# First raw-Bass version of the four-layer graph residual-norm kernel: five hand-synchronised engine streams, split float32r adjacency products, fused Chebyshev layer

A Trainium2 kernel in raw Bass, reviewed for correctness before it was run.

## The reference

~~~python
import numpy as np
import jax
import jax.numpy as jnp
def _softmax(x, axis=-1):
    return jax.nn.softmax(x, axis=axis)
def _gelu(x):
    return jax.nn.gelu(x, approximate=True)
def _silu(x):
    return jax.nn.silu(x)
def _sigmoid(x):
    return jax.nn.sigmoid(x)
def _layernorm(x, axis=-1, eps=1e-05):
    m = jnp.mean(x, axis=axis, keepdims=True)
    v = jnp.var(x, axis=axis, keepdims=True)
    return (x - m) / jnp.sqrt(v + eps)
def _scatter_add(tgt, idx, src, axis=0):
    return tgt.at[idx].add(src)
def _segment_sum(src, seg, n):
    return jax.ops.segment_sum(src, seg, n)
kernel_name = 'mk_adj_resnorm_d4_adj_r2_fe28ea'
def setup_inputs(seed: int=0):
    np.random.seed(seed)
    _w = jnp.asarray
    def _rec_inputs():
        import jax
        import jax.numpy as jnp
        _gk = jax.random.key(seed)
        x = -0.0005207 + 1.001 * jax.random.normal(jax.random.fold_in(_gk, 1), (16, 512, 64), jnp.float32)
        _w = (1.0 + jnp.arange(512, dtype=jnp.float32)) ** (-0.5)
        _w = _w / _w.mean()
        _pij = jnp.clip(0.03125 * _w[:, None] * _w[None, :], 0.0, 1.0)
        _a = jax.random.uniform(jax.random.fold_in(_gk, 2), (16, 512, 512)) < _pij
        _a = jnp.logical_or(_a, jnp.eye(512, dtype=bool))
        _af = _a.astype(jnp.float32)
        _af = _af * jax.random.uniform(jax.random.fold_in(_gk, 3), (16, 512, 512), jnp.float32, 0.05, 1)
        adj = _af
        return (x, adj)
    x, adj = _rec_inputs()
    def _L0_gnn_setup():
        import jax, jax.numpy as jnp
        import numpy as np
        key = jax.random.key(seed)
        k1, k2 = jax.random.split(key)
        B, N, D = (8, 2048, 64)
        x = jax.random.normal(k1, (B, N, D), dtype=jnp.float32)
        A = jax.random.uniform(k2, (B, N, N), dtype=jnp.float32)
        return {'x': x, 'A': A}
    _L0_gnn_all = _L0_gnn_setup()
    _L0_gnn_in = {k: v for k, v in _L0_gnn_all.items() if k in ()}
    del _L0_gnn_all
    def _L1_gnn_setup():
        import jax, jax.numpy as jnp
        import numpy as np
        B, N, F_IN, F_OUT = (32, 1024, 64, 64)
        key = jax.random.key(seed)
        k1, k2, k3 = jax.random.split(key, 3)
        vertices = jax.random.normal(k1, (B, N, F_IN), dtype=jnp.float32)
        g_mat = jax.random.uniform(k2, (B, N, N), dtype=jnp.float32)
        W = jax.random.normal(k3, (F_OUT, F_IN), dtype=jnp.float32) * (1.0 / np.sqrt(F_IN))
        return {'vertices': vertices, 'g_mat': g_mat, 'W': W}
    _L1_gnn_all = _L1_gnn_setup()
    _L1_gnn_in = {k: v for k, v in _L1_gnn_all.items() if k in ('W',)}
    del _L1_gnn_all
    def _L2_gnn_setup():
        import jax, jax.numpy as jnp
        import numpy as np
        K_ORDERS = 4
        def _cheb_forward(inputs, graph, weight, bias):
            B, N, C = inputs.shape
            eye = jnp.eye(N, dtype=graph.dtype)
            d = jnp.sum(graph, axis=-1) ** (-0.5)
            L = eye[None] - d[:, :, None] * graph * d[:, None, :]
            polys = [jnp.broadcast_to(eye, (B, N, N)), L]
            for _ in range(2, K_ORDERS):
                polys.append(2.0 * jnp.matmul(L, polys[-1]) - polys[-2])
            mul_L = jnp.stack(polys[:K_ORDERS], axis=0)
            prop = jnp.einsum('kbnm,bmc->kbnc', mul_L, inputs)
            out = jnp.einsum('kbnc,kcd->bnd', prop, weight[:, 0])
            return out + bias
        key = jax.random.key(seed)
        k1, k2, k3 = jax.random.split(key, 3)
        B, N, C, D = (8, 512, 64, 64)
        inputs = jax.random.normal(k1, (B, N, C), dtype=jnp.float32)
        graph = jax.random.uniform(k2, (B, N, N), dtype=jnp.float32)
        weight = jax.random.normal(k3, (K_ORDERS, 1, C, D), dtype=jnp.float32) * (2.0 / (C + D)) ** 0.5
        bias = jnp.zeros((1, 1, D), dtype=jnp.float32)
        return {'inputs': inputs, 'graph': graph, 'weight': weight, 'bias': bias}
    _L2_gnn_all = _L2_gnn_setup()
    _L2_gnn_in = {k: v for k, v in _L2_gnn_all.items() if k in ('weight', 'bias')}
    del _L2_gnn_all
    def _L3_gnn_setup():
        import jax, jax.numpy as jnp
        import numpy as np
        B, L, F = (8, 2048, 64)
        key = jax.random.key(seed)
        k1, k2, k3, k4 = jax.random.split(key, 4)
        text = jax.random.normal(k1, (B, L, F), dtype=jnp.float32)
        adj = jax.random.uniform(k2, (B, L, L), dtype=jnp.float32)
        weight = jax.random.normal(k3, (F, F), dtype=jnp.float32) * (1.0 / np.sqrt(F))
        bias = jax.random.normal(k4, (F,), dtype=jnp.float32) * 0.01
        return {'text': text, 'adj': adj, 'weight': weight, 'bias': bias}
    _L3_gnn_all = _L3_gnn_setup()
    _L3_gnn_in = {k: v for k, v in _L3_gnn_all.items() if k in ('weight', 'bias')}
    del _L3_gnn_all
    return {'x': x, 'adj': adj, 'L1_gnn_W': _L1_gnn_in['W'], 'L2_gnn_weight': _L2_gnn_in['weight'], 'L2_gnn_bias': _L2_gnn_in['bias'], 'L3_gnn_weight': _L3_gnn_in['weight'], 'L3_gnn_bias': _L3_gnn_in['bias']}
def reference(x, adj, L1_gnn_W, L2_gnn_weight, L2_gnn_bias, L3_gnn_weight, L3_gnn_bias):
    import jax
    import jax.numpy as jnp
    def _L0_gnn_ref(x, A):
        import jax, jax.numpy as jnp
        import numpy as np
        deg = jnp.clip(jnp.sum(A, axis=2, keepdims=True), 1.0, None)
        A_norm = A / deg
        messages = jnp.matmul(A_norm, x)
        return messages
    def _L1_gnn_ref(vertices, g_mat, W):
        import jax, jax.numpy as jnp
        import numpy as np
        B, N, F_IN, F_OUT = (32, 1024, 64, 64)
        agg = jnp.einsum('bnm,bmf->bnf', g_mat, vertices)
        out = jnp.einsum('bnf,of->bno', agg, W)
        return out
    def _L2_gnn_ref(inputs, graph, weight, bias):
        import jax, jax.numpy as jnp
        import numpy as np
        K_ORDERS = 4
        def _cheb_forward(inputs, graph, weight, bias):
            B, N, C = inputs.shape
            eye = jnp.eye(N, dtype=graph.dtype)
            d = jnp.sum(graph, axis=-1) ** (-0.5)
            L = eye[None] - d[:, :, None] * graph * d[:, None, :]
            polys = [jnp.broadcast_to(eye, (B, N, N)), L]
            for _ in range(2, K_ORDERS):
                polys.append(2.0 * jnp.matmul(L, polys[-1]) - polys[-2])
            mul_L = jnp.stack(polys[:K_ORDERS], axis=0)
            prop = jnp.einsum('kbnm,bmc->kbnc', mul_L, inputs)
            out = jnp.einsum('kbnc,kcd->bnd', prop, weight[:, 0])
            return out + bias
        return _cheb_forward(inputs, graph, weight, bias)
    def _L3_gnn_ref(text, adj, weight, bias):
        import jax, jax.numpy as jnp
        import numpy as np
        B, L, F = (8, 2048, 64)
        hidden = jnp.einsum('blf,fo->blo', text, weight)
        out = jnp.einsum('bij,bjo->bio', adj, hidden)
        return out + bias
    x = _layernorm(x + _L0_gnn_ref(x, adj), axis=-1)
    x = _layernorm(x + _L1_gnn_ref(x, adj, L1_gnn_W), axis=-1)
    x = _layernorm(x + _L2_gnn_ref(x, adj, L2_gnn_weight, L2_gnn_bias), axis=-1)
    x = _layernorm(x + _L3_gnn_ref(x, adj, L3_gnn_weight, L3_gnn_bias), axis=-1)
    return x
_drawn_inputs = setup_inputs
def setup_inputs(seed=0):
    import zlib
    import numpy as np
    out = dict(_drawn_inputs(seed))
    spreads = {'L2_gnn_bias': (0.0, 0.1)}
    factors = {'L3_gnn_bias': 8.0}
    for name, (base, spread) in spreads.items():
        noise = np.random.default_rng([zlib.crc32(name.encode()), seed]).standard_normal(out[name].shape)
        drawn = base * np.exp(spread * noise) if base else spread * noise
        out[name] = jnp.asarray(drawn.astype(out[name].dtype))
    for name, factor in factors.items():
        out[name] = (out[name] * factor).astype(out[name].dtype)
    return out
~~~

## The kernel

A first version; none has passed the check yet.

The kernel processes the sixteen graphs in four groups of four slots, pipelining seven stages across the tensor, scalar, vector and Pool engines with hand-written semaphores. Each adjacency block is transposed on chip once per group and split into a rounded float32r part and a remainder. Each feature operand is split the same way, so the large products run in float32r and keep close to fp32 accuracy. The weights and biases are centred in setup, so each layer norm needs only a sum of squares. The Chebyshev polynomial becomes three adjacency products plus one transposed `x/d` term, all accumulated in one PSUM bank per graph. The next group's adjacency is transposed and summed during the current group.

~~~python
import concourse.bass as bass
from concourse import mybir
from contextlib import ExitStack
F32 = mybir.dt.float32
F32R = mybir.dt.float32r
BF16 = mybir.dt.bfloat16
ALU = mybir.AluOpType
ACT = mybir.ActivationFunctionType
AX = mybir.AxisListType
SLOTS = 4
EPS = 1e-5
MEAN, LINEAR, CHEB0, XT, CHEB1, CHEB2, CONV = range(7)
STAGES = 7
NORMS = {MEAN: 0, LINEAR: 1, CHEB2: 2, CONV: 3}
OPERANDS = {MEAN: 0, LINEAR: 1, CHEB0: 2, CHEB1: 3, CHEB2: 4, CONV: 5}
FEEDS = {MEAN: LINEAR, LINEAR: CHEB0, CHEB0: CHEB1, CHEB1: CHEB2, CHEB2: CONV}
PARTS = {MEAN: 0, CHEB0: 1, CHEB1: 2, CHEB2: 3}
JOB_STAGES = (MEAN, LINEAR, CHEB0, CHEB1)
def resnorm_kernel(nc, x, adj, w1, w2, b2, w3, b3, out):
    graphs, nodes, feat = x.shape
    P = 128
    tiles = nodes // P
    jobs = SLOTS * tiles
    groups = graphs // SLOTS
    steps = STAGES * SLOTS
    wide = 2 * feat
    assert wide == P and graphs % SLOTS == 0
    a_view = adj.rearrange("b (t p) m -> b p t m", p=P)
    x_view = x.rearrange("b (t p) f -> b p t f", p=P)
    out_view = out.rearrange("b (t p) f -> b p t f", p=P)
    ctx = ExitStack()
    with ctx:
        def sb(name, shape, dt=F32):
            return ctx.enter_context(nc.sbuf_tensor(name, shape, dt))
        def sem(name):
            return ctx.enter_context(nc.semaphore(name))
        a_rows = [sb(f"a_rows{g}", [P, tiles, nodes]) for g in range(SLOTS)]
        at_hi = sb("at_hi", [P, 2, SLOTS, tiles, nodes], F32R)
        at_lo = sb("at_lo", [P, 2, SLOTS, tiles, nodes], F32R)
        centred = [sb(f"centred{g}", [P, tiles, feat]) for g in range(SLOTS)]
        xf = [sb(f"xf{g}", [P, tiles, feat]) for g in range(SLOTS)]
        xb = [sb(f"xb{g}", [P, tiles, feat]) for g in range(SLOTS)]
        x_over_d = [sb(f"x_over_d{g}", [P, tiles, feat]) for g in range(SLOTS)]
        dx = [sb(f"dx{g}", [P, tiles, feat]) for g in range(SLOTS)]
        operand = [sb(f"operand{g}", [P, tiles, wide], F32R) for g in range(SLOTS)]
        y = [sb(f"y{r}", [P, tiles, feat]) for r in range(2)]
        part = sb("part", [P, tiles, feat])
        square = sb("square", [P, tiles, feat])
        pt_sb = [sb(f"pt_sb{r}", [P, nodes]) for r in range(2)]
        summed = sb("summed", [P, nodes], BF16)
        cols = SLOTS * tiles
        rowsum = sb("rowsum", [P, cols])
        clipped = sb("clipped", [P, cols])
        inv_deg = sb("inv_deg", [P, cols])
        inv_sum = sb("inv_sum", [P, cols])
        d = sb("d", [P, cols])
        inv_d = sb("inv_d", [P, cols])
        feat_sum = sb("feat_sum", [P, cols])
        sumsq = sb("sumsq", [P, cols])
        var_eps = sb("var_eps", [P, cols])
        rstd = sb("rstd", [P, cols])
        minus_half = sb("minus_half", [P, cols])
        ident = sb("ident", [P, P])
        fold_m = {s: sb(f"fold_m{s}", [P, wide]) for s in OPERANDS}
        fold_v0 = sb("fold_v0", [P, wide])
        w1_rows = sb("w1_rows", [feat, wide])
        w2_sb = sb("w2_sb", [P, 4, feat])
        b2_sb = sb("b2_sb", [P, 1, feat])
        b3_sb = sb("b3_sb", [P, 1, feat])
        w_sum = sb("w_sum", [P, 8])
        w_tmp = sb("w_tmp", [P, 2, feat])
        pt = [ctx.enter_context(nc.psum_tensor(f"pt{r}", [P, nodes], F32)) for r in range(2)]
        turned = [ctx.enter_context(nc.psum_tensor(f"turned{r}", [P, nodes], F32)) for r in range(2)]
        folded = [ctx.enter_context(nc.psum_tensor(f"folded{g}", [P, tiles, wide], F32))
                  for g in range(SLOTS)]
        a_loaded = [sem(f"a_loaded{g}") for g in range(SLOTS)]
        x_loaded = [sem(f"x_loaded{g}") for g in range(SLOTS)]
        stored = [sem(f"stored{g}") for g in range(SLOTS)]
        weights_loaded = sem("weights_loaded")
        turned_done = sem("turned_done")
        product_done = sem("product_done")
        fold_done = sem("fold_done")
        w1_turned = sem("w1_turned")
        at_hi_done = sem("at_hi_done")
        rows_summed = sem("rows_summed")
        pt_copied = sem("pt_copied")
        squared = sem("squared")
        hi_done = sem("hi_done")
        at_lo_done = sem("at_lo_done")
        feat_summed = sem("feat_summed")
        centred_done = sem("centred_done")
        part_done = sem("part_done")
        y_done = sem("y_done")
        cheb_done = sem("cheb_done")
        sumsq_done = sem("sumsq_done")
        norm_done = sem("norm_done")
        dx_done = sem("dx_done")
        lo_done = sem("lo_done")
        clip_done = sem("clip_done")
        stats_done = sem("stats_done")
        setup_done = sem("setup_done")
        ident_started = sem("ident_started")
        ident_done = sem("ident_done")
        var_done = sem("var_done")
        rstd_done = sem("rstd_done")
        biased_done = sem("biased_done")
        over_d_done = sem("over_d_done")
        d_done = sem("d_done")
        inv_d_done = sem("inv_d_done")
        def step_count(i, s, g):
            return i * steps + s * SLOTS + g + 1
        def norm_count(i, s, g):
            return i * (len(NORMS) * SLOTS) + NORMS[s] * SLOTS + g + 1
        def operand_count(i, s, g):
            return i * (len(OPERANDS) * SLOTS) + OPERANDS[s] * SLOTS + g + 1
        def part_count(i, s, g):
            return i * (len(PARTS) * SLOTS) + PARTS[s] * SLOTS + g + 1
        def cheb_count(i, s, g):
            return i * (2 * SLOTS) + (s == CHEB1) * SLOTS + g + 1
        def biased_count(i, s, g):
            return i * (2 * SLOTS) + (s == CHEB2) * SLOTS + g + 1
        def slot_count(i, g):
            return i * SLOTS + g + 1
        def job_count(i, job):
            return i * jobs + job + 1
        def cols_of(t, g):
            return t[:, g * tiles:(g + 1) * tiles]
        def by_row(t, g):
            return cols_of(t, g).unsqueeze(2).broadcast_to([P, tiles, feat])
        def stage_slot(n):
            return n // SLOTS, n % SLOTS
        def job_at(n):
            s, g = stage_slot(n)
            if s not in JOB_STAGES:
                return None
            return JOB_STAGES.index(s) * SLOTS + g
        EYE_V = {CHEB0: 0, CHEB1: 1, CHEB2: 2}
        SETUP_STEPS = 24
        block = ctx.enter_context(nc.Block())
        @block.sync
        def _(sp):
            def load_a(p, g):
                sp.dma_start(a_rows[g][:, :, :], a_view[p * SLOTS + g]).then_inc(a_loaded[g], 16)
            def load_x(p, g):
                sp.dma_start(centred[g][:, :, :], x_view[p * SLOTS + g]).then_inc(x_loaded[g], 16)
            def reload_a(p):
                for g in range(SLOTS):
                    sp.wait_ge(turned_done, job_count(p - 1, g * tiles + tiles - 1))
                    sp.wait_ge(rows_summed, job_count(p - 1, g * tiles + tiles - 1))
                    load_a(p, g)
            def reload_x(p):
                for g in range(SLOTS):
                    sp.wait_ge(y_done, norm_count(p - 1, MEAN, g))
                    load_x(p, g)
            def store(i):
                for g in range(SLOTS):
                    sp.wait_ge(norm_done, norm_count(i, CONV, g))
                    sp.dma_start(out_view[i * SLOTS + g], xf[g][:, :, :]).then_inc(stored[g], 16)
            for g in range(SLOTS):
                load_a(0, g)
                load_x(0, g)
            reload_a(1)
            with sp.Fori(0, groups - 2) as i:
                reload_x(i + 1)
                reload_a(i + 2)
                store(i)
            reload_x(groups - 1)
            store(groups - 2)
            store(groups - 1)
            for g in range(SLOTS):
                sp.wait_ge(stored[g], 16 * groups)
        @block.tensor
        def _(pe):
            def turn(p, job):
                g, c = job // tiles, job % tiles
                if c == 0:
                    pe.wait_ge(a_loaded[g], 16 * p + 16)
                if not (isinstance(p, int) and p == 0 and job < 2):
                    pe.wait_ge(at_lo_done, job_count(p, job) - 2)
                for t in range(tiles):
                    last = nc.tensor.transpose(turned[job % 2][:, t * P:(t + 1) * P],
                                               a_rows[g][:, t, c * P:(c + 1) * P], ident[:, :])
                last.then_inc(turned_done, 1)
            def product(i, s, g):
                r = g % 2
                if s != MEAN or g >= 2:
                    pe.wait_ge(pt_copied, step_count(i, s, g) - 2)
                if s == XT:
                    pe.wait_ge(over_d_done, slot_count(i, g))
                    for u in range(tiles // 2):
                        last = nc.tensor.transpose(pt[r][:, u * P:(u + 1) * P],
                                                   x_over_d[g][:, 2 * u:2 * u + 2, :], ident[:, :])
                    last.then_inc(product_done, 1)
                    return
                if s == MEAN:
                    pe.wait_ge(at_lo_done, job_count(i, g * tiles + tiles - 1))
                pe.wait_ge(lo_done, operand_count(i, s, g))
                for c in range(tiles):
                    for a in (at_hi, at_lo):
                        last = nc.tensor.matmul(pt[r][:, :], operand[g][:, c, :], a[:, i % 2, g, c, :],
                                                start=(c == 0 and a is at_hi),
                                                stop=(c == tiles - 1 and a is at_lo))
                last.then_inc(product_done, 1)
            def fold(i, s, g):
                r = g % 2
                pe.wait_ge(pt_copied, step_count(i, s, g))
                if s == MEAN:
                    pe.wait_ge(y_done, i * (len(NORMS) * SLOTS))
                if s == XT:
                    pe.wait_ge(part_done, part_count(i, CHEB0, g))
                    for u in range(tiles // 2):
                        last = nc.tensor.matmul(folded[g][:, 2 * u:2 * u + 2, feat:wide],
                                                pt_sb[r][:, u * P:(u + 1) * P], fold_v0[:, :],
                                                start=False, stop=False, skip_group_check=True)
                    last.then_inc(fold_done, 1)
                    return
                for t in range(tiles):
                    last = nc.tensor.matmul(folded[g][:, t, :], pt_sb[r][:, t * P:(t + 1) * P],
                                            fold_m[s][:, :],
                                            start=(t == 0 and s not in (CHEB1, CHEB2)),
                                            stop=(t == tiles - 1), skip_group_check=True)
                last.then_inc(fold_done, 1)
            pe.wait_ge(ident_done, 1)
            pe.wait_ge(weights_loaded, 16 * 8)
            nc.tensor.transpose(pt[0][:, 0:feat], w1_rows[:, :], ident[0:feat, 0:feat]).then_inc(w1_turned, 1)
            for job in range(jobs):
                turn(0, job)
            pe.wait_ge(setup_done, SETUP_STEPS)
            def group(i, last_group):
                for n in range(steps):
                    s, g = stage_slot(n)
                    product(i, s, g)
                    if job_at(n) is not None and not last_group:
                        turn(i + 1, job_at(n))
                    if n > 0:
                        fold(i, *stage_slot(n - 1))
                fold(i, *stage_slot(steps - 1))
            with pe.Fori(0, groups - 1) as i:
                group(i, False)
            group(groups - 1, True)
        @block.scalar
        def _(act):
            act.dma_start(w1_rows[:, 0:feat], w1).then_inc(weights_loaded, 16)
            act.dma_start(w1_rows[:, feat:wide], w1).then_inc(weights_loaded, 16)
            for half in (0, feat):
                act.dma_start(w2_sb[half:half + feat, :, :],
                              w2.rearrange("k o c d -> c (k o) d")).then_inc(weights_loaded, 16)
                act.dma_start(fold_m[CONV][half:half + feat, 0:feat], w3).then_inc(weights_loaded, 16)
            act.dma_start(b2_sb[:, 0, :], b2[0, 0, :].partition_broadcast(P)).then_inc(weights_loaded, 16)
            act.dma_start(b3_sb[:, 0, :], b3.partition_broadcast(P)).then_inc(weights_loaded, 16)
            def turned_hi(p, job):
                g, c = job // tiles, job % tiles
                act.wait_ge(turned_done, job_count(p, job))
                nc.scalar.activation(at_hi[:, p % 2, g, c, :], turned[job % 2][:, :],
                                     ACT.Copy).then_inc(at_hi_done, 1)
            def sum_rows(p, job):
                g, t = job // tiles, job % tiles
                if t == 0:
                    act.wait_ge(a_loaded[g], 16 * p + 16)
                if g == 0 and t == 0:
                    act.wait_ge(stats_done, p)
                    act.wait_ge(inv_d_done, p)
                if not (isinstance(p, int) and p == 0 and job == 0):
                    act.wait_ge(rows_summed, job_count(p, job) - 1)
                nc.scalar.activation(summed[:, :], a_rows[g][:, t, :], ACT.Copy,
                                     accum_out=rowsum[:, job:job + 1]).then_inc(rows_summed, 1)
            def copy_pt(i, s, g):
                r = g % 2
                act.wait_ge(product_done, step_count(i, s, g))
                if s != MEAN or g >= 2:
                    act.wait_ge(fold_done, step_count(i, s, g) - 2)
                n = nodes if s != XT else tiles // 2 * P
                nc.scalar.activation(pt_sb[r][:, 0:n], pt[r][:, 0:n], ACT.Copy).then_inc(pt_copied, 1)
            def square_y(i, s, g):
                act.wait_ge(y_done, norm_count(i, s, g))
                if not (isinstance(i, int) and i == 0 and s == MEAN and g == 0):
                    act.wait_ge(sumsq_done, norm_count(i, s, g) - 1)
                nc.scalar.activation(square[:, :, :], y[g % 2][:, :, :], ACT.Square).then_inc(squared, 1)
            def hi_first(p, g):
                act.wait_ge(centred_done, slot_count(p, g))
                act.wait_ge(product_done, p * steps - SLOTS + g + 1 if not isinstance(p, int) or p else 0)
                nc.scalar.activation(operand[g][:, :, 0:feat], centred[g][:, :, :],
                                     ACT.Copy).then_inc(hi_done, 1)
            def hi(i, s, g):
                if s == LINEAR:
                    act.wait_ge(dx_done, slot_count(i, g))
                    src = dx[g]
                elif s in (CHEB0, CHEB1):
                    act.wait_ge(cheb_done, cheb_count(i, s, g))
                    src = xf[g]
                else:
                    act.wait_ge(norm_done, norm_count(i, s, g))
                    src = xf[g]
                act.wait_ge(product_done, step_count(i, s, g))
                nc.scalar.activation(operand[g][:, :, 0:feat], src[:, :, :], ACT.Copy).then_inc(hi_done, 1)
            for g in range(SLOTS):
                hi_first(0, g)
            for job in range(jobs):
                turned_hi(0, job)
                sum_rows(0, job)
            def group(i, last_group):
                def incoming(n):
                    copy_pt(i, *stage_slot(n))
                    if job_at(n) is not None and not last_group:
                        turned_hi(i + 1, job_at(n))
                incoming(0)
                incoming(1)
                for n in range(steps):
                    s, g = stage_slot(n)
                    if n > 0:
                        before = stage_slot(n - 1)
                        if before[0] in FEEDS:
                            hi(i, *before)
                    if s in NORMS:
                        square_y(i, s, g)
                    if s == CONV and not last_group:
                        hi_first(i + 1, g)
                    if job_at(n) is not None and not last_group:
                        sum_rows(i + 1, job_at(n))
                    if n + 2 < steps:
                        incoming(n + 2)
            with act.Fori(0, groups - 1) as i:
                group(i, False)
            group(groups - 1, True)
        @block.vector
        def _(dve):
            count = [0]
            def setup(ins):
                count[0] += 1
                ins.then_inc(setup_done, 1)
                dve.wait_ge(setup_done, count[0])
            def sum_feat(p, g):
                dve.wait_ge(x_loaded[g], 16 * p + 16)
                nc.vector.tensor_reduce(cols_of(feat_sum, g), centred[g][:, :, :], AX.X, ALU.add)\
                    .then_inc(feat_summed, 1)
            def centre(p, g):
                dve.wait_ge(feat_summed, slot_count(p, g))
                nc.vector.scalar_tensor_tensor(centred[g][:, :, :], by_row(feat_sum, g), -1.0 / feat,
                                               centred[g][:, :, :], ALU.mult, ALU.add)\
                    .then_inc(centred_done, 1)
            def lo_first(p, g):
                dve.wait_ge(hi_done, operand_count(p, MEAN, g))
                nc.vector.tensor_tensor(operand[g][:, :, feat:wide], centred[g][:, :, :],
                                        operand[g][:, :, 0:feat].bitcast(F32), ALU.subtract)\
                    .then_inc(lo_done, 1)
            def turned_lo(p, job):
                g, c = job // tiles, job % tiles
                dve.wait_ge(at_hi_done, job_count(p, job))
                nc.vector.tensor_tensor(at_lo[:, p % 2, g, c, :], turned[job % 2][:, :],
                                        at_hi[:, p % 2, g, c, :].bitcast(F32), ALU.subtract)\
                    .then_inc(at_lo_done, 1)
            def clip(p):
                dve.wait_ge(rows_summed, job_count(p, jobs - 1))
                nc.vector.tensor_scalar(clipped[:, :], rowsum[:, :], 1.0, None, ALU.max).then_inc(clip_done, 1)
            def invert(p):
                dve.wait_ge(clip_done, p + 1)
                nc.vector.reciprocal(inv_deg[:, :], clipped[:, :])
                nc.vector.reciprocal(inv_sum[:, :], rowsum[:, :]).then_inc(stats_done, 1)
            def read_fold(i, s, g):
                own = folded[g][:, :, 0:feat]
                dve.wait_ge(fold_done, step_count(i, s, g))
                if s == MEAN:
                    dve.wait_ge(stats_done, i + 1)
                    nc.vector.tensor_tensor(part[:, :, :], own, by_row(inv_deg, g), ALU.mult)\
                        .then_inc(part_done, 1)
                    residual = centred[g]
                elif s in (CHEB0, CHEB1):
                    factor = -1.0 if s == CHEB0 else -2.0
                    nc.vector.scalar_tensor_tensor(part[:, :, :], own, factor, by_row(inv_sum, g),
                                                   ALU.mult, ALU.mult).then_inc(part_done, 1)
                    dve.wait_ge(part_done, part_count(i, s, g))
                    if s == CHEB0:
                        dve.wait_ge(biased_done, biased_count(i, LINEAR, g))
                        dve.wait_ge(over_d_done, slot_count(i, g))
                    nc.vector.tensor_tensor(xf[g][:, :, :], part[:, :, :], dx[g][:, :, :], ALU.add)\
                        .then_inc(cheb_done, 1)
                    return
                elif s == CHEB2:
                    nc.vector.scalar_tensor_tensor(part[:, :, :], folded[g][:, :, feat:wide], -1.0,
                                                   by_row(d, g), ALU.mult, ALU.mult).then_inc(part_done, 1)
                    residual = xb[g]
                elif s == LINEAR:
                    residual = xf[g]
                else:
                    dve.wait_ge(biased_done, biased_count(i, CHEB2, g))
                    residual = xb[g]
                if s in (MEAN, CHEB2):
                    dve.wait_ge(part_done, part_count(i, s, g))
                    own = part[:, :, :]
                nc.vector.tensor_tensor(y[g % 2][:, :, :], own, residual[:, :, :], ALU.add)\
                    .then_inc(y_done, 1)
            def sum_squares(i, s, g):
                dve.wait_ge(squared, norm_count(i, s, g))
                nc.vector.tensor_reduce(cols_of(sumsq, g), square[:, :, :], AX.X, ALU.add)\
                    .then_inc(sumsq_done, 1)
            def normalise(i, s, g):
                dve.wait_ge(rstd_done, norm_count(i, s, g))
                if s == MEAN:
                    dve.wait_ge(stored[g], 16 * i)
                nc.vector.tensor_tensor(xf[g][:, :, :], y[g % 2][:, :, :], by_row(rstd, g), ALU.mult)\
                    .then_inc(norm_done, 1)
                if s == LINEAR:
                    dve.wait_ge(norm_done, norm_count(i, s, g))
                    dve.wait_ge(d_done, i + 1)
                    nc.vector.tensor_tensor(dx[g][:, :, :], xf[g][:, :, :], by_row(d, g), ALU.mult)\
                        .then_inc(dx_done, 1)
            def lo(i, s, g):
                dve.wait_ge(hi_done, operand_count(i, FEEDS[s], g))
                src = dx[g] if s == LINEAR else xf[g]
                nc.vector.tensor_tensor(operand[g][:, :, feat:wide], src[:, :, :],
                                        operand[g][:, :, 0:feat].bitcast(F32), ALU.subtract)\
                    .then_inc(lo_done, 1)
            setup(nc.vector.memset(minus_half[:, :], -0.5))
            for s in (MEAN, LINEAR, CONV):
                setup(nc.vector.memset(fold_m[s][:, feat:wide], 0.0))
            setup(nc.vector.memset(fold_v0[:, :], 0.0))
            for g in range(SLOTS):
                sum_feat(0, g)
                centre(0, g)
            for g in range(SLOTS):
                lo_first(0, g)
            dve.wait_ge(ident_done, 1)
            for s in (MEAN, CHEB0, CHEB1, CHEB2):
                setup(nc.vector.tensor_tensor(fold_m[s][:, 0:feat], ident[:, 0:feat], ident[:, feat:wide],
                                              ALU.add))
            dve.wait_ge(weights_loaded, 16 * 8)
            dve.wait_ge(w1_turned, 1)
            w1_t = fold_m[LINEAR][:, 0:feat]
            w3_c = fold_m[CONV][:, 0:feat]
            setup(nc.vector.tensor_copy(w1_t, pt[0][:, 0:feat]))
            nc.vector.tensor_reduce(w_sum[:, 0:4], w2_sb[:, :, :], AX.X, ALU.add)
            nc.vector.tensor_reduce(w_sum[:, 4:5], w1_t, AX.X, ALU.add)
            nc.vector.tensor_reduce(w_sum[:, 5:6], w3_c, AX.X, ALU.add)
            nc.vector.tensor_reduce(w_sum[:, 6:7], b2_sb[:, 0, :], AX.X, ALU.add)
            setup(nc.vector.tensor_reduce(w_sum[:, 7:8], b3_sb[:, 0, :], AX.X, ALU.add))
            setup(nc.vector.scalar_tensor_tensor(w2_sb[:, :, :], w_sum[:, 0:4].unsqueeze(2).broadcast_to([P, 4, feat]),
                                                 -1.0 / feat, w2_sb[:, :, :], ALU.mult, ALU.add))
            for n, w in enumerate((w1_t, w3_c, b2_sb[:, 0, :], b3_sb[:, 0, :])):
                setup(nc.vector.scalar_tensor_tensor(w, w_sum[:, 4 + n:5 + n].broadcast_to([P, feat]),
                                                     -1.0 / feat, w, ALU.mult, ALU.add))
            w_k = [w2_sb[:, k, :] for k in range(4)]
            v1, v2, v3 = (fold_m[s][:, feat:wide] for s in (CHEB0, CHEB1, CHEB2))
            setup(nc.vector.tensor_scalar(v3, w_k[3], 2.0, None, ALU.mult))
            setup(nc.vector.scalar_tensor_tensor(v2, w_k[3], 2.0, w_k[2], ALU.mult, ALU.add))
            setup(nc.vector.tensor_scalar(v2, v2, 2.0, None, ALU.mult))
            setup(nc.vector.scalar_tensor_tensor(w_tmp[:, 0, :], w_k[3], 3.0, w_k[1], ALU.mult, ALU.add))
            setup(nc.vector.scalar_tensor_tensor(v1, w_k[2], 2.0, w_tmp[:, 0, :], ALU.mult, ALU.add))
            setup(nc.vector.tensor_tensor(w_tmp[:, 0, :], w_k[0], w_k[1], ALU.add))
            setup(nc.vector.tensor_tensor(w_tmp[:, 1, :], w_k[2], w_k[3], ALU.add))
            for h in range(2):
                rows = slice(h * feat, (h + 1) * feat)
                ins = nc.vector.scalar_tensor_tensor(fold_v0[rows, rows], w_tmp[rows, 0, :], -1.0,
                                                     w_tmp[rows, 1, :], ALU.mult, ALU.subtract)
            setup(ins)
            assert count[0] == SETUP_STEPS, count[0]
            for job in range(jobs):
                turned_lo(0, job)
            clip(0)
            invert(0)
            def group(i, last_group):
                def split_job(n):
                    if n < steps and job_at(n) is not None and not last_group:
                        turned_lo(i + 1, job_at(n))
                split_job(0)
                for n in range(steps):
                    s, g = stage_slot(n)
                    before = stage_slot(n - 1) if n > 0 else (None, None)
                    if before[0] in NORMS:
                        normalise(i, *before)
                    if s != XT:
                        read_fold(i, s, g)
                    if before[0] in FEEDS:
                        lo(i, *before)
                    if s == CONV and not last_group and g > 0:
                        lo_first(i + 1, g - 1)
                    split_job(n + 1)
                    if s in NORMS:
                        sum_squares(i, s, g)
                    if s == CHEB2 and not last_group:
                        sum_feat(i + 1, g)
                        centre(i + 1, g)
                    if (s, g) == (CONV, 0) and not last_group:
                        clip(i + 1)
                        invert(i + 1)
                normalise(i, CONV, SLOTS - 1)
                if not last_group:
                    lo_first(i + 1, SLOTS - 1)
            with dve.Fori(0, groups - 1) as i:
                group(i, False)
            group(groups - 1, True)
        @block.gpsimd
        def _(pool):
            nc.gpsimd.memset(ident[:, :], 0.0).then_inc(ident_started, 1)
            pool.wait_ge(ident_started, 1)
            nc.gpsimd.affine_select(out=ident[:, :], in_=ident[:, :], compare_op=ALU.not_equal, fill=1.0,
                                    base=0, pattern=[[-1, P]], channel_multiplier=1).then_inc(ident_done, 1)
            def root(p):
                pool.wait_ge(rows_summed, job_count(p, jobs - 1))
                if not isinstance(p, int) or p:
                    pool.wait_ge(part_done, p * (len(PARTS) * SLOTS))
                nc.gpsimd.tensor_tensor(d[:, :], rowsum[:, :], minus_half[:, :], ALU.pow).then_inc(d_done, 1)
                pool.wait_ge(d_done, p + 1)
                nc.gpsimd.tensor_tensor(inv_d[:, :], rowsum[:, :], d[:, :], ALU.mult).then_inc(inv_d_done, 1)
            def root_var(i, s, g):
                pool.wait_ge(sumsq_done, norm_count(i, s, g))
                nc.gpsimd.tensor_scalar(cols_of(var_eps, g), cols_of(sumsq, g), 1.0 / feat, EPS,
                                        ALU.mult, ALU.add).then_inc(var_done, 1)
                pool.wait_ge(var_done, norm_count(i, s, g))
                nc.gpsimd.tensor_tensor(cols_of(rstd, g), cols_of(var_eps, g), cols_of(minus_half, g),
                                        ALU.pow).then_inc(rstd_done, 1)
            def add_bias(i, s, g):
                bias = b2_sb if s == LINEAR else b3_sb
                pool.wait_ge(norm_done, norm_count(i, s, g))
                nc.gpsimd.tensor_tensor(xb[g][:, :, :], xf[g][:, :, :], bias[:, :, :].broadcast_to([P, tiles, feat]),
                                        ALU.add).then_inc(biased_done, 1)
            def over_d(i, g):
                pool.wait_ge(norm_done, norm_count(i, LINEAR, g))
                pool.wait_ge(inv_d_done, i + 1)
                nc.gpsimd.tensor_tensor(x_over_d[g][:, :, :], xf[g][:, :, :], by_row(inv_d, g), ALU.mult)\
                    .then_inc(over_d_done, 1)
            pool.wait_ge(setup_done, SETUP_STEPS)
            root(0)
            def group(i, last_group):
                for n in range(steps):
                    s, g = stage_slot(n)
                    before = stage_slot(n - 1) if n > 0 else (None, None)
                    if before[0] == LINEAR:
                        over_d(i, before[1])
                        add_bias(i, *before)
                    if before[0] == CHEB2:
                        add_bias(i, *before)
                    if s in NORMS:
                        root_var(i, s, g)
                    if (s, g) == (CONV, 0) and not last_group:
                        root(i + 1)
            with pool.Fori(0, groups - 1) as i:
                group(i, False)
            group(groups - 1, True)
_INS = ['x', 'adj', 'L1_gnn_W', 'L2_gnn_weight', 'L2_gnn_bias', 'L3_gnn_weight', 'L3_gnn_bias']
_OUTS = [((16, 512, 64), 'float32')]
def kernel(**inputs):
    import numpy as _np
    import concourse.bacc as _bacc
    from concourse import mybir as _mybir
    from concourse.bass_utils import run_bass_kernel_spmd as _run
    nc = _bacc.Bacc("TRN2", target_bir_lowering=False, num_devices=1)
    arrays, args = {}, []
    for name in _INS:
        a = _np.ascontiguousarray(inputs[name])
        arrays[f"in_{name}_dram"] = a
        args.append(nc.dram_tensor(f"in_{name}_dram", a.shape, _mybir.dt.from_np(a.dtype), kind="ExternalInput").ap())
    for i, (shape, dtype) in enumerate(_OUTS):
        dt = _mybir.dt.from_np(_np.dtype(dtype))
        args.append(nc.dram_tensor(f"out_{i}_dram", shape, dt, kind="ExternalOutput").ap())
    resnorm_kernel(nc, *args)
    r = _run(nc, [arrays], core_ids=[0])
    got = tuple(r.results[0][f"out_{i}_dram"] for i in range(len(_OUTS)))
    return got[0]
~~~

## The check

The check is the build for the chip, then a run in the instruction-level simulator with its race detector on. The run must end, and the outputs must be finite and agree with the reference within bounds. The ways it can end:

A. it passes
B. a data race: two accesses to the same memory (SBUF, PSUM or DRAM) that nothing orders, a PSUM bank conflict among them
C. a semaphore race: a wait that different increments can meet, or an increment or clear that is not ordered with a wait and can change what the wait sees
D. deadlock or hang: instructions wait on each other for ever, whether the build finds the cycle, the simulator stops, or the run times out
E. NaN or inf turns up in an output or on the way
F. wrong values: finite, but they differ from the reference by more than the check allows
G. a read of memory that was never written or still holds another tile's data, or an access out of bounds
H. the build refuses the kernel: no space, an operand or instruction that the hardware rules do not allow, or a check of the builder such as low-precision accumulation
I. the chip stops the program with an error

## The review, before the run

**Space.** SBUF adds up to 209,120 bytes per partition, about 204.2 KiB. The Trainium skill's SBUF page gives about 208 KiB usable, so it fits with little slack. PSUM is exactly eight banks: two `pt`, two `turned`, four `folded`.

**Algebra.**
- Removing the feature mean commutes with left multiplication by A, so centring x, the weight outputs and both biases is valid.
- CHEB0 gives d·T1x. CHEB1's fold keeps accumulating (`start` is false), so `own` is A(dx + dT1x) and `xf` becomes d·T2x.
- The required coefficients of Sx, ST1x and ST2x are W1+2W2+3W3, 2W2+4W3 and 2W3. They match `v1`, `v2`, `v3`; `fold_v0` is −(W0+W1+W2+W3), and the sign is undone by the −1 at CHEB2.

**PSUM bits.** The t=0 fold clears the bank's bits and t=1..3 overwrite. XT, CHEB1 and CHEB2 then add onto written columns. XT waits for `part_count(i, CHEB0, g)`, so DVE has finished reading that bank.

**`folded` reuse.** Most later folds sit behind a product that needs `lo_done`, which DVE issues after its read. Across groups, `pe.wait_ge(y_done, i * (len(NORMS) * SLOTS))` covers CONV.

**`pt` and `pt_sb`.** The two-back waits are skipped for MEAN g<2. The previous group's `fold(CONV, 3)` already waited for every copy, and that fold precedes the new product in PE order.

**`turned` and parity buffers.** PE waits for `job_count(p, job) - 2` on `at_lo_done`. Parity (i+1)%2 was last read by group i−1 products, which precede `turn(i + 1, ...)` on PE.

**`operand`.** `hi` waits for that stage's product. In `hi_first`, p·28−4+g+1 equals `step_count(p-1, CONV, g)`.

**`xf`, `xb`, `dx`, `x_over_d`.** CHEB0 waits for both Pool readers before overwriting `xf`. CONV waits for `biased_done`. MEAN waits for `stored[g]` at 16·i.

**Row statistics.** `sum_rows` at job 0 waits for `stats_done` and `inv_d_done` at p. `root` waits for all of the previous group's parts before changing `d`.

**Loads.** `reload_a` waits for both the last transpose and the last row sum. `reload_x` waits for the MEAN `y_done`. Each slot's semaphore has at most one DMA in flight. `weights_loaded` has eight, and its waiters need the full 128.

**Counts.** Setup makes 24 increments. Every compute semaphore has one producing engine, incrementing in the order its count function assumes; `hi(CHEB2,3)` precedes `hi_first(i+1,0)`, for example.

**Deadlock.** PE step n needs DVE `lo(n-4)` from DVE step n−3. That needs ACT step n−3 and `fold(n-3)`, which PE issues at step n−2. ACT's two-step lead needs `product(n+2)`, whose operand was made at step n−1. SP reaches each `store(i)` before `normalise(i+1, MEAN)` needs it. No cycle appears.

**Same-engine reads.** DVE results read back by DVE are covered by waits (`part_done`, `clip_done` and `feat_summed` among them) or by a round trip through ACT or Pool. Unwaited same-engine reuse, such as `part` in CHEB0, is write-after-read on an in-order engine.

**Numerics.** Each row has a positive diagonal, so `pow` and `reciprocal` stay finite. The throwaway `summed` is BF16, but `rowsum` is F32, and the Trainium skill's activation-table page says the accumulator adds fp32 results.

**Least trusted.** The builder's acceptance of unusual operands is the open question. XT's `transpose` takes a 3-D input `x_over_d[g][:, 2 * u:2 * u + 2, :]`, and its fold writes `[128, 2, 64]` from a 2-D moving operand. Element counts and strides are right, but a strict shape check would refuse them. Pool `ALU.pow` in `tensor_tensor`, `i % 2` as a run-time index and the BF16 dump beside `accum_out` carry similar doubt.

Chances: A 60%, B 8%, C 3%, D 4%, E 1%, F 6%, G 2%, H 15%, I 1%.

Forecast: A

## The result

The version failed with a data race.

~~~text
RaceCondition: Single-core race (core 0)
WRITE(part) without proper synchronization with prior op READ(part) which is DVE instruction #110, but this WRITE is only synchronized with DVE instructions through #109.
Prior Instruction I-2741 : DVE TensorTensor wait:S[over_d_done]>=R[DVE_tmp_2738] out=[dt.float32@xf0_set:[[256, 128], [1, 256]]] in=[dt.float32@part_set:[[256, 128], [1, 256]], dt.float32@dx0_set:[[256, 128], [1, 256]]] op=AluOpType.add  update:S[cheb_done]++1
Current Instruction I-2761 : DVE TensorScalarPtr wait:S[fold_done]>=R[DVE_tmp_2758] out=[dt.float32@part_set:[[256, 128], [1, 256]]] in=[dt.float32@folded1_set:[[512, 128], [128, 4], [1, 64]], -1, dt.float32@inv_sum_set+4:[[16, 128], [1, 4], [0, 64]]] op0=AluOpType.mult reverse0=False op1=AluOpType.mult reverse1=False apply_transpose=False is_tensor_scalar_addr=False is_scalar_tensor_tensor=True is_tensor_tensor_scan=False negate_second_output=False  update:S[part_done]++1
~~~

## The repair

A later version passed the same check. Against the failing version:

~~~diff
--- before.py
+++ after.py
@@ -56,10 +56,11 @@
         d = sb("d", [P, cols])
         inv_d = sb("inv_d", [P, cols])
         feat_sum = sb("feat_sum", [P, cols])
-        sumsq = sb("sumsq", [P, cols])
+        variance = sb("variance", [P, cols])
         var_eps = sb("var_eps", [P, cols])
         rstd = sb("rstd", [P, cols])
         minus_half = sb("minus_half", [P, cols])
+        eps = sb("eps", [P, cols])
         ident = sb("ident", [P, P])
         fold_m = {s: sb(f"fold_m{s}", [P, wide]) for s in OPERANDS}
         fold_v0 = sb("fold_v0", [P, wide])
@@ -92,7 +93,7 @@
         part_done = sem("part_done")
         y_done = sem("y_done")
         cheb_done = sem("cheb_done")
-        sumsq_done = sem("sumsq_done")
+        variance_done = sem("variance_done")
         norm_done = sem("norm_done")
         dx_done = sem("dx_done")
         lo_done = sem("lo_done")
@@ -135,7 +136,7 @@
                 return None
             return JOB_STAGES.index(s) * SLOTS + g
         EYE_V = {CHEB0: 0, CHEB1: 1, CHEB2: 2}
-        SETUP_STEPS = 24
+        SETUP_STEPS = 25
         block = ctx.enter_context(nc.Block())
         @block.sync
         def _(sp):
@@ -274,8 +275,9 @@
             def square_y(i, s, g):
                 act.wait_ge(y_done, norm_count(i, s, g))
                 if not (isinstance(i, int) and i == 0 and s == MEAN and g == 0):
-                    act.wait_ge(sumsq_done, norm_count(i, s, g) - 1)
-                nc.scalar.activation(square[:, :, :], y[g % 2][:, :, :], ACT.Square).then_inc(squared, 1)
+                    act.wait_ge(variance_done, norm_count(i, s, g) - 1)
+                nc.scalar.activation(square[:, :, :], y[g % 2][:, :, :], ACT.Square,
+                                     scale=feat ** -0.5).then_inc(squared, 1)
             def hi_first(p, g):
                 act.wait_ge(centred_done, slot_count(p, g))
                 act.wait_ge(product_done, p * steps - SLOTS + g + 1 if not isinstance(p, int) or p else 0)
@@ -358,6 +360,12 @@
                 nc.vector.reciprocal(inv_sum[:, :], rowsum[:, :]).then_inc(stats_done, 1)
             def read_fold(i, s, g):
                 own = folded[g][:, :, 0:feat]
+                if (s, g) == (CHEB2, 0):
+                    dve.wait_ge(cheb_done, cheb_count(i, CHEB1, SLOTS - 1))
+                elif s == CHEB1 or s == CHEB0 and g > 0:
+                    dve.wait_ge(cheb_done, cheb_count(i, s, g) - 1)
+                elif s in (MEAN, CHEB2) and g > 0:
+                    dve.wait_ge(y_done, norm_count(i, s, g) - 1)
                 dve.wait_ge(fold_done, step_count(i, s, g))
                 if s == MEAN:
                     dve.wait_ge(stats_done, i + 1)
@@ -391,8 +399,8 @@
                     .then_inc(y_done, 1)
             def sum_squares(i, s, g):
                 dve.wait_ge(squared, norm_count(i, s, g))
-                nc.vector.tensor_reduce(cols_of(sumsq, g), square[:, :, :], AX.X, ALU.add)\
-                    .then_inc(sumsq_done, 1)
+                nc.vector.tensor_reduce(cols_of(variance, g), square[:, :, :], AX.X, ALU.add)\
+                    .then_inc(variance_done, 1)
             def normalise(i, s, g):
                 dve.wait_ge(rstd_done, norm_count(i, s, g))
                 if s == MEAN:
@@ -411,6 +419,7 @@
                                         operand[g][:, :, 0:feat].bitcast(F32), ALU.subtract)\
                     .then_inc(lo_done, 1)
             setup(nc.vector.memset(minus_half[:, :], -0.5))
+            setup(nc.vector.memset(eps[:, :], EPS))
             for s in (MEAN, LINEAR, CONV):
                 setup(nc.vector.memset(fold_m[s][:, feat:wide], 0.0))
             setup(nc.vector.memset(fold_v0[:, :], 0.0))
@@ -502,9 +511,9 @@
                 pool.wait_ge(d_done, p + 1)
                 nc.gpsimd.tensor_tensor(inv_d[:, :], rowsum[:, :], d[:, :], ALU.mult).then_inc(inv_d_done, 1)
             def root_var(i, s, g):
-                pool.wait_ge(sumsq_done, norm_count(i, s, g))
-                nc.gpsimd.tensor_scalar(cols_of(var_eps, g), cols_of(sumsq, g), 1.0 / feat, EPS,
-                                        ALU.mult, ALU.add).then_inc(var_done, 1)
+                pool.wait_ge(variance_done, norm_count(i, s, g))
+                nc.gpsimd.tensor_tensor(cols_of(var_eps, g), cols_of(variance, g), cols_of(eps, g),
+                                        ALU.add).then_inc(var_done, 1)
                 pool.wait_ge(var_done, norm_count(i, s, g))
                 nc.gpsimd.tensor_tensor(cols_of(rstd, g), cols_of(var_eps, g), cols_of(minus_half, g),
                                         ALU.pow).then_inc(rstd_done, 1)
~~~

## Which parts matter

Each of these was run through the same check:

- only the part of the repair at lines 138 to 138 (from `SETUP_STEPS = 24`) of the failing version: was refused by the build ("AssertionError: 24 /   line 555, in kernel: resnorm_kernel(nc, *args) /   line 325, in resnorm_kernel: @block.vector")
- the repair without its part at lines 138 to 138 (from `SETUP_STEPS = 24`) of the failing version: was refused by the build ("AssertionError: 25 /   line 564, in kernel: resnorm_kernel(nc, *args) /   line 327, in resnorm_kernel: @block.vector")

## Why

`part` is one buffer shared by all four slots. In `CHEB0` and `CHEB1`, `read_fold` writes it with a `scalar_tensor_tensor`, waits on `part_done`, then reads it in the add that makes `xf[g]` and increments `cheb_done`. The function then returns. The next slot's call waits on `fold_done` and writes `part` again, and nothing in between waits for the previous slot's add.

The tool names this pair. The prior instruction is the add into `xf0`, with `over_d_done` as its wait, so it is `CHEB0` slot 0. The current one reads `folded1` with factor -1 and writes `part`, so it is `CHEB0` slot 1. The DVE's own wait on `part_done` covers slot 0's write of `part`. That fits "only synchronized with DVE instructions through #109", with the add as #110.

`fold_done` does not close the gap. Number the steps of a group from 0, so `CHEB0` slot 0 is step 8.
- PE issues slot 1's fold at step 10, after `product` of slot 2 and the transpose of job 10.
- That product needs `lo` of `LINEAR` slot 2, and that transpose needs `at_lo` of job 8. DVE issues both in step 7.
- The add is in step 8, so no semaphore that slot 1 waits on follows from it.

`MEAN` uses `part` the same way without this gap. Each slot's `sum_squares` waits on `squared`, which ACT raises only after `y_done`. `CHEB0` and `CHEB1` are not in `NORMS`, so they have no such round trip. Their `lo` does wait on a value that follows from `cheb_done`, but one step late, after the next slot's write.

The same derivation leaves seven unordered pairs per group: `CHEB0` slots 1 to 3, `CHEB1` slots 1 to 3, and `CHEB2` slot 0 against the add of `CHEB1` slot 3. The tool reported one; the other six are not run.

The cure is the block of waits at the head of `read_fold`. For `CHEB0` slot 1, `cheb_count(i, s, g) - 1` is 8i+1, exactly the increment of slot 0's add. For `CHEB2` slot 0 the wait is 8i+8, the add of `CHEB1` slot 3. Each wait is for an instruction already issued on the same engine, so it adds no cycle. It makes the second instruction wait for the first to complete, which is an order in fact and not only for the checker.

By the code, some of these waits are redundant. `CHEB1` slot 0 is already behind `lo` of `CHEB0` slot 3. The `y_done` waits for `MEAN` and `CHEB2` at g > 0 repeat what `sum_squares` gives. No run removes any of them.

The rest of the diff does not touch `part`. It scales the square by `feat ** -0.5`, renames `sumsq` to `variance`, and adds epsilon from a tensor.

The two runs of parts show only that `SETUP_STEPS` must match the new `eps` memset: each was stopped by the assert on the count. They do not test the waits.

Not settled: whether the waits alone would pass, and whether the variance change was needed for something behind the race.

## On a chip

Harm on a chip is not shown. The pair is a write after a read of the same bytes by two DVE instructions, with `lo` of `LINEAR` slot 3 and, outside the last group, `turned_lo` of job 9 issued between them, and the Trainium skill's "VectorE: DVE Perf Modes" page measures stale data only for a same-engine read after a write, while it describes a drain between operations that it says is not a data-visibility fence. What is established is the checker's objection; whether the later write could overtake the earlier read is settled by nothing shown.

## The review in hindsight

The review reached the exact place and passed it: "Unwaited same-engine reuse, such as `part` in CHEB0, is write-after-read on an in-order engine." It took issue order on one engine as an order that the race detector accepts. Nothing it cited supports that.

The code pointed the other way. `read_fold` waits on `part_done` between two neighbouring DVE instructions, and `setup` waits after almost every instruction, so the kernel itself orders its own engine by semaphores.

A count would also have shown the gap. `MEAN` slots are separated by the wait on `squared`, `CHEB0` slots by no wait that follows from the previous slot's add, and `fold_done` for slot 1 depends only on DVE work up to step 7. The review offered "a round trip through ACT or Pool" for results read back, which is not in question; it looked for no such round trip before the later writes of `part`.

The least-trusted place went to operand shapes, the Pool `ALU.pow` and the run-time index, all of which the build accepted: the failure came from the race detector. Race stood at 8%.

## What to carry to other kernels

In hand-synchronised kernels, check a single scratch buffer reused by successive slots for write after read as well as read after write, even when one engine does both. In this run the race detector did not accept issue order on the DVE as ordering; find a semaphore that the next writer waits on and that follows from the previous reader's completion. When one path is safe only through an incidental round trip, look for the paths that return before it.
